# A change to a kernel

A Trainium2 kernel in raw Bass. Each change is traced through the code before it is run; then its result is given, and at the end why.

## The kernel

This version passes the check below.

~~~python
from contextlib import ExitStack
import concourse.bass as bass
from concourse import mybir
F32 = mybir.dt.float32
F16 = mybir.dt.float16
U8 = mybir.dt.uint8
ALU = mybir.AluOpType
ACT = mybir.ActivationFunctionType
AX = mybir.AxisListType
P = 128
PSUM_COLS = 512
def conv_preact_kernel(nc, x, w_co, w_ci, bias0, cmask, imask, k_v, k_h, b_h, b_v, w1t, b1,
                       ident, group_avg, pick, x1_sel, out):
    NI, C, H, W = x.shape
    HH = H // 2
    BL = 4
    CH = HH // BL
    SPLIT = k_v.shape[0]
    K = k_v.shape[1]
    PAD = K // 2
    BAND = HH + PAD
    TW = BAND + PAD
    ZW = W + 2
    RING = 4 * BL
    XS = 7
    SB = 12
    SA0 = 8
    SX = CH - SB
    N = 2 * W
    ZS = 64.0
    BIAS = 256
    WS = 512.0
    SUMS = 16
    PAIRS = SPLIT // 2
    DG = 4
    assert 2 * C == P and H == W and CH % 4 == 0 and CH % XS == 0 and CH % DG == 0 and SB % 4 == 0 and SA0 % 4 == 0
    assert SUMS + PAIRS + 2 < CH - 1 and CH - SB <= 18 and CH - SA0 <= 20
    halves = (slice(0, C), slice(C, P))
    s_dram = nc.dram_tensor("s_x1_split", (SPLIT, H, W), F32, kind="Internal").ap()
    d_dram = nc.dram_tensor("s_dw_out", (SPLIT, H, W), F32, kind="Internal").ap()
    skew = nc.dram_tensor("s_taps", (2 * SPLIT, HH, 2 * P + 1), F32, kind="Internal")
    with ExitStack() as ctx:
        def sb(name, shape, dt=F32):
            return ctx.enter_context(nc.sbuf_tensor(name, shape, dt))
        def sem(name):
            return ctx.enter_context(nc.semaphore(name))
        x1 = sb("x1", [P, HH, W])
        xt = sb("xt", [P, XS, BL, W])
        z32 = sb("z32", [P, 2, BL, W])
        zh = sb("zh", [P, RING, ZW], F16)
        zl = sb("zl", [P, RING, ZW], F16)
        xe = sb("xe", [P, W])
        e32 = sb("e32", [P, W])
        eh = sb("eh", [P, ZW], F16)
        el = sb("el", [P, ZW], F16)
        xs = sb("xs", [P, 2, BL, W])
        gt = sb("gt", [P, 2, BL, W])
        toe = sb("toe", [HH, 2 * SPLIT, TW])
        zt = sb("zt", [HH, 4, 2, W])
        pa = sb("pa", [HH, 4, 2, W])
        work = sb("work", [P, 4, 2, W])
        wt = sb("wt", [P, 2, 9, C], F16)
        w1s = sb("w1s", [P, C])
        w1n = sb("w1n", [P, C])
        gavg = sb("gavg", [P, P])
        ones = sb("ones", [P, P])
        pick_sb = sb("pick_sb", [P, SPLIT])
        sel = sb("sel", [P, 2])
        st1 = sb("st1", [P, 2 * CH, 6])
        st2 = sb("st2", [P, 2 * CH, 6])
        mv = sb("mv", [P, 2, 2])
        v = sb("v", [P, 40])
        bcin = sb("bcin", [P, 2 * SPLIT])
        bc = sb("bc", [P, 2 * SPLIT])
        dbias = sb("dbias", [HH, SPLIT, 2])
        m8 = sb("m8", [P, 2], U8)
        bhv = sb("bhv", [1, 2, SPLIT])
        ps = ctx.enter_context(nc.psum_tensor("ps", [P, 8, PSUM_COLS], F32))
        def col(k):
            return v[:, k:k + 1]
        (B0, B1, SOUT, MINV, MAXV, AMAX, RAMAX, CM, IM, M1, R1, NB1, RS2, SH2, BU, T0, T1,
         PW) = range(18)
        (MU, DM, SQ, VE, R0, NT), (MU2, DM2, SQ2, VE2, R02, NT2) = range(18, 24), range(24, 30)
        GATE, GATE2 = 30, 31
        dt_ = work[0:HH]
        def flat(ap):
            return ap.rearrange("p a b -> p (a b)")
        wco_sb = flat(x1[:, 1:4, :])[:, 0:9 * C]
        wci_sb = flat(x1[:, 4:7, :])[:, 0:9 * C].rearrange("p (t c) -> p t c", c=C)
        wsc = flat(x1[:, 7:10, :])[:, 0:9 * C].rearrange("p (t c) -> p t c", c=C)
        rb = x1[:, 10, 0:C]
        idn = x1[0:C, 11, 0:C]
        dia = x1[0:C, 12, 0:C]
        taps = flat(pa[0:2 * SPLIT, 0])[:, 0:2 * P]
        def vsum(c):
            home = (gt[:], work[:])[c // (SPLIT // 2)]
            return home.rearrange("p a b w -> p (a b) w")[:, c % (SPLIT // 2), :]
        first = [xs[:, 0], xs[:, 1], gt[:, 0], gt[:, 1]]
        params_in, taps_in, taps_out, toe_in = map(sem, ("params_in", "taps_in", "taps_out", "toe_in"))
        prep = sem("prep")
        prep_pe = sem("prep_pe")
        x_in = [sem(f"x_in{k}") for k in range(XS)]
        first_in = [sem(f"first_in{k}") for k in range(4)]
        s_in = [sem(f"s_in{k}") for k in range(4)]
        edge_in = [sem(f"edge_in{h}") for h in range(2)]
        edge_zh = [sem(f"edge_zh{h}") for h in range(2)]
        edge_z32 = [sem(f"edge_z32{h}") for h in range(2)]
        edge_zl = [sem(f"edge_zl{h}") for h in range(2)]
        stat_used = sem("stat_used")
        zh_done, z32_done, zl_done = sem("zh_done"), sem("z32_done"), sem("zl_done")
        conv_top, conv_done, evac_done = sem("conv_top"), sem("conv_done"), sem("evac_done")
        st2_done, saved = sem("st2_done"), sem("saved")
        g1_step, g1_mm, g1_pow = sem("g1_step"), sem("g1_mm"), sem("g1_pow")
        g2_step, g2_mm, g2_pow = sem("g2_step"), sem("g2_mm"), sem("g2_pow")
        zt_in = [sem(f"zt_in{k}") for k in range(4)]
        znorm, va_done = sem("znorm"), sem("va_done")
        pa_done, vb_done, dw_done = sem("pa_done"), sem("vb_done"), sem("dw_done")
        d_out = [sem(f"d_out{k}") for k in range(4)]
        d_in = [sem(f"d_in{k}") for k in range(CH // DG)]
        r_in = [sem(f"r_in{k}") for k in range(4)]
        mix_done = sem("mix_done")
        gelu_done, sum_done = sem("gelu_done"), sem("sum_done")
        o_out = [sem(f"o_out{k}") for k in range(4)]
        CV0, EV0, ZL0 = 3, 7, 2
        G1_STEPS, G1_MMS = 11, 2
        G2_STEPS, G2_MMS = 15, 4
        QS = SPLIT // 4
        XU = CH // XS
        OU = CH // 4
        block = ctx.enter_context(nc.Block())
        def images(eng, phase, between):
            phase(-1, False, True, True)
            with eng.Fori(0, NI - 2) as n:
                between(n, True, True)
                phase(n, True, True, True)
            between(NI - 2, True, False)
            phase(NI - 2, True, True, False)
            between(NI - 1, False, False)
            phase(NI - 1, True, False, False)
        def last(n):
            return isinstance(n, int) and n == NI - 1
        def conv_bank(c):
            return 2 * (c % 2)
        def mix_bank(n, j):
            return 4 + 2 * (j % 2) if last(n) else 4
        def result(j):
            if j % 4 < 2:
                return gt[:, j % 2]
            return work[:, 2 * (j % 2):2 * (j % 2) + 2].rearrange("p a b w -> p (a b) w")
        def early(m):
            return SA0 if isinstance(m, int) and m == 1 else SB
        def stats_home(m, k):
            return first[k % 4 if k < early(m) else k % 2]
        def stats_sem(m, k):
            return s_in[k % 4 if k < early(m) else k % 2]
        def stats_count(m, k):
            e = early(m)
            use = k // 4 if k < e else e // 4 + (k - e) // 2
            b = k % 4 if k < e else k % 2
            if isinstance(m, int) and m == 1:
                return 32 * (use + 1)
            per = SB // 4 + (SX // 2 if b < 2 else 0)
            before = SA0 // 4 + ((CH - SA0) // 2 if b < 2 else 0)
            return 32 * (before + per * (m - 2) + use + 1)
        def ring(c):
            return slice(BL * (c % 4), BL * (c % 4) + BL)
        both = (0, 1)
        def load_stats(eng, m, k, hs):
            e = early(m)
            if k < 4:
                eng.wait_ge(stat_used, m * CH + 3)
            else:
                eng.wait_ge(stat_used, m * CH + k - (4 if k < e + 2 else 2) + 4)
            for h in hs:
                r = HH * h + BL * k
                eng.dma_start(stats_home(m, k)[halves[h]], x[m][:, r:r + BL, :]).then_inc(stats_sem(m, k), 16)
        def load_x(eng, m, c, hs):
            eng.wait_ge(evac_done, m * CH + c + 1)
            for h in hs:
                r = HH * h + BL * c
                eng.dma_start(xt[halves[h], c % XS], x[m][:, r:r + BL, :]).then_inc(x_in[c % XS], 16)
        @block.sync
        def _(sp):
            def store(n, j):
                sp.wait_ge(sum_done, n * CH + j + 2)
                for h, half in enumerate(halves):
                    r = HH * h + BL * j
                    sp.dma_start(out[n][:, r:r + BL, :], result(j)[half]).then_inc(o_out[j % 4], 16)
            def save(m, c, k):
                sp.wait_ge(evac_done, m * CH + c + k + EV0)
                for h in range(2):
                    r = HH * h + BL * c
                    sp.dma_start(s_dram[:, r:r + BL * k, :], x1[C * h:C * h + SPLIT, BL * c:BL * (c + k), :]
                                 ).then_inc(saved, 16)
            def load_edge(m, h):
                sp.wait_ge(edge_z32[h], m)
                r = HH - h
                sp.dma_start(xe[halves[h], :], x[m][:, r, :]).then_inc(edge_in[h], 16)
            def load_first(t, u):
                k = 4 * t + u
                if not (isinstance(t, int) and t == 0):
                    sp.wait_ge(stat_used, k)
                for h, half in enumerate(halves):
                    sp.dma_start(first[u][half], x[0][:, bass.ds(HH * h + k * BL, BL), :]
                                 ).then_inc(first_in[u], 16)
            for u in range(4):
                load_first(0, u)
            for half in halves:
                masks = [m.bitcast(U8).rearrange("a c -> c a") for m in (cmask, imask)]
                for dst, src in ((wco_sb[half], w_co), (wci_sb[half], w_ci), (v[half, B0:B0 + 1], bias0),
                                 (v[half, B1:B1 + 1], b1), (m8[half, 0:1], masks[0]),
                                 (m8[half, 1:2], masks[1])):
                    sp.dma_start(dst, src).then_inc(params_in, 16)
            sp.dma_start(idn, ident).then_inc(params_in, 16)
            sp.dma_start(gavg[:], group_avg).then_inc(params_in, 16)
            sp.dma_start(pick_sb[:], pick).then_inc(params_in, 16)
            sp.dma_start(sel[:], x1_sel).then_inc(params_in, 16)
            sp.dma_start(bhv[:, 0, :], b_h).then_inc(params_in, 16)
            sp.dma_start(bhv[:, 1, :], b_v).then_inc(params_in, 16)
            sp.wait_ge(prep, 1)
            off = HH - 1
            sp.dma_start(taps[0:SPLIT, off:off + K], k_v).then_inc(taps_in, 16)
            sp.dma_start(taps[SPLIT:2 * SPLIT, off:off + K], k_h).then_inc(taps_in, 16)
            for half in halves:
                sp.dma_start(w1s[half, :], w1t).then_inc(taps_in, 16)
            with sp.Fori(1, CH // 4) as t:
                for u in range(4):
                    load_first(t, u)
            load_edge(0, 1)
            for c in range(6):
                load_x(sp, 0, c, both)
            load_edge(0, 0)
            for k in range(SA0 + 1):
                load_stats(sp, 1, k, both)
            def skew_out():
                sp.wait_ge(taps_in, 64)
                sp.dma_start(skew.ap()[:, :, 0:2 * P],
                             taps.rearrange("f (a k) -> f a k", a=1).broadcast_to([2 * SPLIT, HH, 2 * P])
                             ).then_inc(taps_out, 16)
            def toe_back():
                sp.wait_ge(taps_out, 16)
                sp.dma_start(toe[:], bass.AP(skew, off, [[2 * P, HH], [HH * (2 * P + 1), 2 * SPLIT], [1, TW]])
                             ).then_inc(toe_in, 16)
            def phase(n, mix, conv, stats):
                m = n + 1
                ahead = SB if mix else SA0
                for j in range(CH):
                    if mix:
                        store(n, j)
                    if conv:
                        if j + 6 < CH:
                            load_x(sp, m, j + 6, both)
                        elif stats:
                            if j + 6 == CH:
                                load_edge(m + 1, 1)
                            load_x(sp, m + 1, j + 6 - CH, both)
                            if j == CH - 1:
                                load_edge(m + 1, 0)
                    if stats and j + ahead + 1 < CH:
                        load_stats(sp, m + 1, j + ahead + 1, both)
                    if conv and j == CH - 1:
                        save(m, j - 1, 1)
                        save(m, j, 1)
                    elif conv and j and j % 2 == 0:
                        save(m, j - 2, 2)
                    if not mix and j == 1:
                        skew_out()
                    if not mix and j == 3:
                        toe_back()
            def between(n, conv, stats):
                if stats:
                    for k in range(2):
                        load_stats(sp, n + 2, k, both)
                    for u in (0, 1):
                        sp.wait_ge(o_out[u], 1 + 32 * OU * n)
                    for k in range(2, 4):
                        load_stats(sp, n + 2, k, both)
                sp.wait_ge(saved, (n + 1) * 16 * (CH + 2))
                def load_plane(c):
                    sp.dma_start(zt[:, c % 4], s_dram[c:c + 1].rearrange("a (m p) w -> p (a m) w", m=2)
                                 ).then_inc(zt_in[c % 4], 16)
                for c in range(4):
                    load_plane(c)
                for c in range(SPLIT - 4):
                    sp.wait_ge(va_done, n * SPLIT + c + 1)
                    load_plane(c + 4)
                    if stats and c + 4 < SB + 1:
                        load_stats(sp, n + 2, c + 4, both)
            images(sp, phase, between)
            for u in range(4):
                sp.wait_ge(o_out[u], 1 + 32 * OU * NI)
        @block.gpsimd
        def _(pool):
            def power(step, count, ve, r0, done):
                pool.wait_ge(step, count)
                nc.gpsimd.tensor_tensor(col(r0), col(ve), col(PW), ALU.pow).then_inc(done, 1)
            def rest(m, c):
                big = m * CH + c
                pool.wait_ge(conv_top, big + 1)
                pool.wait_ge(zh_done, big + 1)
                pool.wait_ge(z32_done, big + 1)
                nc.gpsimd.tensor_tensor(zl[:, ring(c), 1:W + 1], z32[:, c % 2], zh[:, ring(c), 1:W + 1],
                                        ALU.subtract).then_inc(zl_done, 1)
            power(g1_step, 5, VE, R0, g1_pow)
            rest(0, 0)
            rest(0, 1)
            rest(0, 2)
            def phase(n, mix, conv, stats):
                m = n + 1
                for j in range(CH):
                    if conv and j + 3 < CH:
                        rest(m, j + 3)
                    if stats and j == CH - 4:
                        power(g1_step, G1_STEPS * (n + 2) + 5, VE, R0, g1_pow)
                    if stats and j + 3 >= CH:
                        rest(m + 1, j + 3 - CH)
            def between(n, conv, stats):
                power(g2_step, G2_STEPS * n + 7, VE2, R02, g2_pow)
            images(pool, phase, between)
        @block.scalar
        def _(act):
            def norm(m, c):
                big = m * CH + c
                act.wait_ge(x_in[c % XS], 32 * (XU * m + c // XS + 1))
                act.wait_ge(conv_top, big + 1)
                if c == 0:
                    act.wait_ge(g1_step, G1_STEPS * (m + 1))
                nc.scalar.activation(zh[:, ring(c), 1:W + 1], xt[:, c % XS], ACT.Identity,
                                     bias=col(NB1), scale=col(R1)).then_inc(zh_done, 1)
                act.wait_ge(zl_done, big + 1)
                nc.scalar.activation(z32[:, c % 2], xt[:, c % XS], ACT.Identity,
                                     bias=col(NB1), scale=col(R1)).then_inc(z32_done, 1)
            def norm_edge(m, h):
                half = halves[h]
                act.wait_ge(edge_in[h], 16 * (m + 1))
                act.wait_ge(edge_zl[h], m)
                if h == 0:
                    act.wait_ge(conv_done, m * CH + CV0)
                nc.scalar.activation(eh[half, 1:W + 1], xe[half, :], ACT.Identity,
                                     bias=v[half, NB1:NB1 + 1], scale=v[half, R1:R1 + 1]).then_inc(edge_zh[h], 1)
                nc.scalar.activation(e32[half, :], xe[half, :], ACT.Identity,
                                     bias=v[half, NB1:NB1 + 1], scale=v[half, R1:R1 + 1]).then_inc(edge_z32[h], 1)
            norm(0, 0)
            norm_edge(0, 1)
            norm(0, 1)
            norm(0, 2)
            def load_d(q):
                k = DG * BL
                for h in range(2):
                    r = HH * h + k * q
                    act.dma_start(x1[C * h:C * h + SPLIT, k * q:k * q + k, :], d_dram[:, r:r + k, :]
                                 ).then_inc(d_in[q], 16)
            def restore(n, j):
                act.wait_ge(mix_done, n * CH + j + 1)
                if j >= 4:
                    act.wait_ge(sum_done, n * CH + j - 2)
                for h in range(2):
                    r = HH * h + BL * j
                    act.dma_start(x1[C * h:C * h + SPLIT, BL * j:BL * j + BL, :], s_dram[:, r:r + BL, :]
                                 ).then_inc(r_in[j % 4], 16)
            def phase(n, mix, conv, stats):
                m = n + 1
                def gelu(j):
                    restore(n, j)
                    if stats and j < 2:
                        act.wait_ge(stat_used, (m + 1) * CH + SB + 3)
                    act.wait_ge(o_out[j % 4], 1 + 32 * (OU * n + j // 4))
                    g, b = result(j), mix_bank(n, j)
                    nc.scalar.activation(flat(g[:, 0:2]), ps[:, b, 0:N], ACT.Gelu, bias=col(BU), scale=1.0)
                    for h in range(2):
                        ins = nc.scalar.activation(flat(g[halves[h], 2:4]), ps[halves[1 - h], b + 1, 0:N],
                                                   ACT.Gelu, bias=v[halves[h], BU:BU + 1], scale=1.0)
                    ins.then_inc(gelu_done, 1)
                if mix:
                    gelu(0)
                for j in range(CH):
                    if conv:
                        if j + 3 < CH:
                            norm(m, j + 3)
                        elif stats:
                            norm(m + 1, j + 3 - CH)
                            if j + 3 == CH:
                                norm_edge(m + 1, 1)
                        if j == 4:
                            norm_edge(m, 0)
                    if mix:
                        if j % DG == 0 and j // DG + 2 < CH // DG:
                            load_d(j // DG + 2)
                        if j + 1 < CH:
                            gelu(j + 1)
            def between(n, conv, stats):
                act.wait_ge(g2_step, G2_STEPS * (n + 1))
                def plane_norm(c):
                    act.wait_ge(zt_in[c % 4], 16 * (QS * n + c // 4 + 1))
                    nc.scalar.activation(zt[:, c % 4], zt[:, c % 4], ACT.Identity, bias=bc[0:HH, c + SPLIT:c + SPLIT + 1],
                                         scale=bc[0:HH, c:c + 1]).then_inc(znorm, 1)
                def plane_turn(c):
                    act.wait_ge(va_done, n * SPLIT + c + 1)
                    act.wait_ge(vb_done, n * SPLIT + c + 1)
                    nc.scalar.copy(flat(pa[:, c % 4]), ps[0:HH, 4 + c % 2, 0:N]).then_inc(pa_done, 1)
                def store_plane(c):
                    act.wait_ge(dw_done, n * SPLIT + c + 3)
                    act.dma_start(d_dram[c:c + 1].rearrange("a (m p) w -> p (a m) w", m=2), dt_[:, c % 4]
                                  ).then_inc(d_out[c % 4], 16)
                for c in range(3):
                    plane_norm(c)
                for c in range(SPLIT):
                    plane_turn(c)
                    if c + 3 < SPLIT:
                        plane_norm(c + 3)
                    if c >= 3:
                        store_plane(c - 3)
                for c in range(SPLIT - 3, SPLIT):
                    store_plane(c)
                for u in range(4):
                    act.wait_ge(d_out[u], 1 + (n + 1) * 16 * QS)
                for q in range(2):
                    load_d(q)
            images(act, phase, between)
        @block.tensor
        def _(pe):
            convs, tails, mixes = (pe.alloc_register(name) for name in ("convs", "tails", "mixes"))
            pe.reg_mov(convs, EV0 - 1)
            pe.reg_mov(tails, ZL0 + 2)
            pe.reg_mov(mixes, 1)
            def turn(count, most):
                return pe.snap(count, min_val=0, max_val=most)
            def wait_turn(sem, at, count, step=1):
                pe.wait_ge(sem, at)
                pe.reg_add(count, count, step)
            pe.wait_ge(prep, 8)
            nc.tensor.matmul(ps[:, 7, 0:C], ones[0:C, :], dia, start=True, stop=True).then_inc(prep_pe, 1)
            def group(step, count, mm, out_col, rhs):
                pe.wait_ge(step, count)
                nc.tensor.matmul(ps[:, 7, out_col:out_col + 1], gavg[:], rhs, start=True, stop=True).then_inc(mm, 1)
            def tile_of(h, g):
                return halves[h if g == 0 else 1 - h]
            TILES = ((0, 0), (1, 0), (0, 1), (1, 1))
            def pieces(c, h, g, ky):
                got = []
                for e in range(2):
                    i = BL * c + 2 * g + ky - 1 + e
                    if i in (-1, HH):
                        if (i == -1) == (h == 1):
                            got.append((True, 0, 1, e))
                    elif got and not got[-1][0] and got[-1][1] + 1 == i % RING:
                        got[-1] = (False, got[-1][1], 2, 0)
                    else:
                        got.append((False, i % RING, 1, e))
                return got
            def conv_chunk(m, c):
                big = m * CH + c
                at = turn(convs, NI * CH + EV0)
                pe.wait_ge(zh_done, big + 1)
                pe.wait_ge(zl_done, big + 1 + ZL0)
                if c in (0, CH - 1):
                    pe.wait_ge(edge_zl[c == 0], m + 1)
                wait_turn(evac_done, at, convs)
                terms = ((0, zh, eh), (1, zh, eh), (0, zl, el))
                rows = (1, 0, 2) if c % 4 == 0 else (0, 1, 2)
                late = []
                for q, ky in enumerate(rows):
                    if q == 2 and c < CH - 1:
                        at = turn(tails, NI * CH + ZL0 + 2)
                        pe.wait_ge(zh_done, big + 2)
                        wait_turn(zl_done, at, tails, 2 if c == CH - 2 else 1)
                    for t, (hl, zz, ee) in enumerate(terms):
                        for kx in range(3):
                            for h, g in TILES:
                                for edge, row, nr, e in pieces(c, h, g, ky):
                                    if edge:
                                        late.append((hl, ee, ky, kx, h, g, e))
                                        continue
                                    ins = nc.tensor.matmul(
                                        ps[tile_of(h, g), conv_bank(c) + g, e * W:(e + nr) * W],
                                        wt[halves[h], hl, 3 * ky + kx, :], zz[halves[h], row:row + nr, kx:kx + W],
                                        start=(q == 0 and t == 0 and kx == 0), stop=(q == 2 and t == 2 and kx == 2),
                                        skip_group_check=True)
                    if ky == 0:
                        ins.then_inc(conv_top, 1)
                for hl, ee, ky, kx, h, g, e in late:
                    ins = nc.tensor.matmul(ps[tile_of(h, g), conv_bank(c) + g, e * W:(e + 1) * W],
                                           wt[halves[h], hl, 3 * ky + kx, :], ee[halves[h], kx:kx + W],
                                           start=False, stop=True, skip_group_check=True)
                ins.then_inc(conv_done, 1)
            def mix_chunk(n, j):
                at = turn(mixes, NI * CH + 1)
                pe.wait_ge(d_in[j // DG], 32 * (n + 1))
                if last(n):
                    pe.wait_ge(gelu_done, n * CH + j + (0 if j >= 2 else 1))
                else:
                    wait_turn(gelu_done, at, mixes)
                for h, g in TILES:
                    r = BL * j + 2 * g
                    ins = nc.tensor.matmul(ps[tile_of(h, g), mix_bank(n, j) + g, 0:N], w1n[halves[h], :],
                                           x1[halves[h], r:r + 2, :], start=True, stop=True)
                ins.then_inc(mix_done, 1)
            group(g1_step, 1, g1_mm, 0, mv[:, 0, 0:1])
            group(g1_step, 4, g1_mm, 1, col(VE))
            conv_chunk(0, 0)
            def column_sums(k):
                if k == 0:
                    pe.wait_ge(toe_in, 16)
                if k >= 2:
                    pe.wait_ge(prep, 12 + k - 1)
                for e in range(2):
                    o = ps[0:HH, 4 + k % 2, e * H:(e + 1) * H]
                    nc.tensor.matmul(o[:, 0:BAND], ones[0:HH, 0:HH], toe[:, 2 * k + e, PAD:TW], start=(e == 0),
                                     stop=False, skip_group_check=True)
                    ins = nc.tensor.matmul(o[:, H - BAND:H], ones[0:HH, 0:HH], toe[:, 2 * k + e, 0:BAND],
                                           start=False, stop=(e == 1), skip_group_check=True)
                ins.then_inc(prep_pe, 1)
            def filter_bias(k):
                pe.wait_ge(prep, 12 + k + 1)
                for c in (2 * k, 2 * k + 1):
                    for m in range(2):
                        ins = nc.tensor.matmul(ps[0:HH, 6, BIAS + 2 * c + m:BIAS + 2 * c + m + 1],
                                               vsum(c)[0:1, m * HH:(m + 1) * HH], ones[0:1, 0:1],
                                               start=True, stop=True)
                if k == PAIRS - 1:
                    ins.then_inc(prep_pe, 1)
            def phase(n, mix, conv, stats):
                m = n + 1
                if not mix:
                    conv_chunk(m, 1)
                if mix:
                    for j in range(3):
                        mix_chunk(n, j)
                for j in range(CH):
                    if conv and j + 2 < CH:
                        conv_chunk(m, j + 2)
                    if mix and j + 3 < CH:
                        mix_chunk(n, j + 3)
                    if stats and j == CH - 8:
                        group(g1_step, G1_STEPS * (m + 1) + 1, g1_mm, 0, mv[:, 0, 0:1])
                    if stats and j == CH - 7:
                        group(g1_step, G1_STEPS * (m + 1) + 4, g1_mm, 1, col(VE))
                    if stats and j == CH - 1:
                        conv_chunk(m + 1, 0)
                    if not mix:
                        if SUMS <= j < SUMS + PAIRS:
                            column_sums(j - SUMS)
                        if SUMS + 2 <= j < SUMS + 2 + PAIRS:
                            filter_bias(j - SUMS - 2)
            def between(n, conv, stats):
                if conv:
                    conv_chunk(n + 1, 1)
                group(g2_step, G2_STEPS * n + 2, g2_mm, 2, mv[:, 1, 0:1])
                group(g2_step, G2_STEPS * n + 5, g2_mm, 3, col(VE2))
                pe.wait_ge(g2_step, G2_STEPS * n + 13)
                nc.tensor.matmul(ps[:, 7, 8:8 + 2 * SPLIT], ones[:], bcin[:], start=True, stop=True
                                 ).then_inc(g2_mm, 1)
                for half in halves:
                    ins = nc.tensor.matmul(ps[half, 7, 4:5], w1s[half, :], v[half, SH2:SH2 + 1], start=True, stop=True)
                ins.then_inc(g2_mm, 1)
                def filtered(o, planes, band):
                    for m in range(2):
                        nc.tensor.matmul(o[:, m * H:m * H + BAND], planes[0][:, m * HH:(m + 1) * HH],
                                         band[:, PAD:TW], start=(m == 0), stop=False, skip_group_check=True)
                        ins = nc.tensor.matmul(o[:, m * H + H - BAND:m * H + H], planes[1][:, m * HH:(m + 1) * HH],
                                               band[:, 0:BAND], start=False, stop=(m == 1), skip_group_check=True)
                    return ins
                def vertical(c):
                    pe.wait_ge(znorm, n * SPLIT + c + 1)
                    pe.wait_ge(pa_done, n * SPLIT + c + 3)
                    filtered(ps[0:HH, 4 + c % 2, :], [zt[:, c % 4, k] for k in range(2)], toe[:, c, :]
                             ).then_inc(va_done, 1)
                def horizontal(c):
                    pe.wait_ge(pa_done, n * SPLIT + c + 5)
                    pe.wait_ge(dw_done, n * SPLIT + c + 1)
                    filtered(ps[0:HH, 6 + c % 2, :], [pa[:, c % 4, k] for k in range(2)], toe[:, c + SPLIT, :]
                             ).then_inc(vb_done, 1)
                vertical(0)
                vertical(1)
                for c in range(SPLIT):
                    if c + 2 < SPLIT:
                        vertical(c + 2)
                    horizontal(c)
            images(pe, phase, between)
        @block.vector
        def _(dve):
            dve_ = nc.vector
            def chunk_stats(m, k):
                dve.wait_ge(stats_sem(m, k), stats_count(m, k))
                half_stats(k, stats_home(m, k))
            def half_stats(k, chunk):
                for r in range(2):
                    ins = dve_.bn_stats(st1[:, bass.ds(2 * k + r, 1), :].rearrange("p a s -> p (a s)"),
                                        chunk[:, 2 * r:2 * r + 2, :])
                ins.then_inc(stat_used, 1)
            def first_stats(t):
                for u in range(4):
                    dve.wait_ge(first_in[u], 32 * (t + 1))
                    half_stats(4 * t + u, first[u])
            def step(ins):
                at[0] += 1
                ins.then_inc(prep, 1)
                dve.wait_ge(prep, at[0])
            at = [0]
            ahead = [(stat_used, 3), (zl_done, ZL0), (conv_top, CV0), (conv_done, CV0), (evac_done, EV0), (vb_done, 4), (pa_done, 4),
                     (dw_done, 2), (gelu_done, 1), (sum_done, 1)] + [(q, 1) for q in d_out + o_out]
            for k, (q, start) in enumerate(ahead):
                dve_.memset(bcin[:, k:k + 1], 0.0).then_inc(q, start)
            dve_.memset(ones[:], 1.0)
            dve_.memset(v[:, PW:PW + 1], -0.5)
            for zz in (zh, zl):
                dve_.memset(zz[:], 0.0)
            for ee in (eh, el):
                dve_.memset(ee[:], 0.0)
            step(dve_.memset(taps, 0.0))
            with dve.Fori(0, 2) as t:
                first_stats(t)
            dve.wait_ge(params_in, 16 * 18)
            dve_.tensor_reduce(col(MAXV), wco_sb, AX.X, ALU.max)
            dve_.tensor_copy(v[:, CM:CM + 2], m8[:])
            step(dve_.tensor_reduce(col(MINV), wco_sb, AX.X, ALU.min))
            step(dve_.tensor_scalar(col(MINV), col(MINV), -1.0, 1e-30, ALU.mult, ALU.max))
            step(dve_.tensor_tensor(col(AMAX), col(MAXV), col(MINV), ALU.max))
            dve_.tensor_scalar(col(SOUT), col(AMAX), 1.0 / (WS * ZS), None, ALU.mult)
            step(dve_.reciprocal(col(RAMAX), col(AMAX)))
            step(dve_.tensor_scalar(col(RAMAX), col(RAMAX), col(CM), WS, ALU.mult, ALU.mult))
            dve_.tensor_scalar(col(B0), col(B0), col(CM), None, ALU.mult)
            step(dve_.tensor_scalar(dia, idn, v[0:C, RAMAX:RAMAX + 1], None, ALU.mult))
            first_stats(2)
            step(dve_.tensor_scalar(wsc, wci_sb, col(IM), None, ALU.mult))
            dve.wait_ge(prep_pe, 1)
            step(dve_.tensor_copy(rb, ps[:, 7, 0:C]))
            step(dve_.tensor_tensor(wsc, wsc, rb.rearrange("p (a c) -> p a c", a=1).broadcast_to([P, 9, C]), ALU.mult))
            first_stats(3)
            step(dve_.tensor_copy(wt[:, 0], wsc))
            step(dve_.tensor_tensor(wt[:, 1], wsc, wt[:, 0], ALU.subtract))
            assert at[0] == 12, at
            first_stats(4)
            first_stats(5)
            first_stats(6)
            def spread(link, mm, count, src, b, mu, dm, sq, ve):
                dve.wait_ge(mm, count)
                dve_.tensor_copy(col(mu), ps[:, 7, b:b + 1])
                link(dve_.tensor_tensor(col(dm), src[:, 0:1], ps[:, 7, b:b + 1], ALU.subtract))
                link(dve_.tensor_tensor(col(sq), col(dm), col(dm), ALU.mult))
                return dve_.tensor_tensor(col(ve), src[:, 1:2], col(sq), ALU.add)
            def newton(link, ve, r0, nt):
                link(dve_.tensor_tensor(col(nt), col(r0), col(r0), ALU.mult))
                link(dve_.tensor_tensor(col(nt), col(nt), col(ve), ALU.mult))
                link(dve_.tensor_scalar(col(nt), col(nt), -0.5, 1.5, ALU.mult, ALU.add))
                link(dve_.tensor_tensor(col(r0), col(r0), col(nt), ALU.mult))
            def gn1(m, stage):
                base = G1_STEPS * m
                done = [(0, 1, 4, 5, 9)[stage]]
                def link(ins):
                    done[0] += 1
                    ins.then_inc(g1_step, 1)
                    dve.wait_ge(g1_step, base + done[0])
                if stage == 0:
                    dve.wait_ge(stat_used, 3 + (m + 1) * CH)
                    dve_.memset(col(GATE), 0.0)
                    dve_.bn_aggr(mv[:, 0, :], st1[:]).then_inc(g1_step, 1)
                elif stage == 1:
                    spread(link, g1_mm, G1_MMS * m + 1, mv[:, 0, :], 0, MU, DM, SQ, VE).then_inc(g1_step, 1)
                    dve.wait_ge(g1_step, base + 4)
                elif stage == 2:
                    dve.wait_ge(g1_mm, G1_MMS * m + 2)
                    link(dve_.tensor_scalar(col(VE), ps[:, 7, 1:2], 1e-5, None, ALU.add))
                elif stage == 3:
                    dve.wait_ge(g1_pow, m + 1)
                    newton(link, VE, R0, NT)
                else:
                    dve.wait_ge(z32_done, m * CH)
                    dve_.tensor_copy(col(M1), col(MU))
                    link(dve_.tensor_scalar(col(R1), col(R0), ZS, None, ALU.mult))
                    link(dve_.scalar_tensor_tensor(col(NB1), col(MU), -1.0, col(R1), ALU.mult, ALU.mult))
                    assert done[0] == G1_STEPS
            def rest_edge(m, h):
                half = halves[h]
                dve.wait_ge(edge_zh[h], m + 1)
                dve.wait_ge(edge_z32[h], m + 1)
                dve_.tensor_tensor(el[half, 1:W + 1], e32[half, :], eh[half, 1:W + 1], ALU.subtract
                                   ).then_inc(edge_zl[h], 1)
            for stage in range(5):
                gn1(0, stage)
            rest_edge(0, 1)
            for k in range(SA0):
                chunk_stats(1, k)
            def phase(n, mix, conv, stats):
                m = n + 1
                ahead = SB if mix else SA0
                def add(j):
                    dve.wait_ge(gelu_done, n * CH + j + 2)
                    dve.wait_ge(r_in[j % 4], 32 * (OU * n + j // 4 + 1))
                    dve_.scalar_tensor_tensor(result(j), result(j), col(B0), x1[:, BL * j:BL * j + BL, :],
                                              ALU.add, ALU.add).then_inc(sum_done, 1)
                def conv_out(j):
                    if mix:
                        dve.wait_ge(sum_done, n * CH + j + 2)
                    dve.wait_ge(conv_done, m * CH + j + 1 + CV0)
                    b, r = conv_bank(j), BL * j
                    dve_.scalar_tensor_tensor(flat(x1[:, r:r + 2, :]), ps[:, b, 0:N], col(SOUT),
                                              flat(xt[:, j % XS, 0:2, :]), ALU.mult, ALU.add)
                    for h, half in enumerate(halves):
                        ins = dve_.scalar_tensor_tensor(flat(x1[half, r + 2:r + 4, :]), ps[halves[1 - h], b + 1, 0:N],
                                                        v[half, SOUT:SOUT + 1], flat(xt[half, j % XS, 2:4, :]),
                                                        ALU.mult, ALU.add)
                    ins.then_inc(evac_done, 1)
                def x1_stats(j):
                    dve.wait_ge(evac_done, m * CH + j + 1 + EV0)
                    for r in range(2):
                        ins = dve_.bn_stats(st2[:, 2 * j + r, :], x1[:, BL * j + 2 * r:BL * j + 2 * r + 2, :])
                    if j == CH - 1:
                        ins.then_inc(st2_done, 1)
                if mix:
                    add(0)
                for j in range(CH):
                    if conv:
                        conv_out(j)
                        x1_stats(j)
                        if stats and j + 3 == CH:
                            rest_edge(m + 1, 1)
                        if j == 4:
                            rest_edge(m, 0)
                    if mix and j + 1 < CH:
                        add(j + 1)
                    if stats and j + ahead < CH:
                        chunk_stats(m + 1, j + ahead)
                    if stats:
                        at = {CH - 8: [0], CH - 7: [1], CH - 6: [2], CH - 4: [3, 4]}
                        for stage in at.get(j, []):
                            gn1(m + 1, stage)
                    if not mix:
                        k = j - SUMS - 1
                        if 0 <= k < PAIRS:
                            dve.wait_ge(prep_pe, 2 + k)
                            for e in range(2):
                                c = 2 * k + e
                                ins = dve_.tensor_scalar(vsum(c)[0:1], ps[0:1, 4 + k % 2, e * H:(e + 1) * H],
                                                         bhv[:, 0, c:c + 1], bhv[:, 1, c:c + 1], ALU.mult, ALU.add)
                            ins.then_inc(prep, 1)
                        if k == PAIRS + 1:
                            dve.wait_ge(prep_pe, 2 + PAIRS)
                            dve_.tensor_copy(dbias[:].rearrange("p c m -> p (c m)"), ps[0:HH, 6, BIAS:BIAS + 2 * SPLIT])
            def between(n, conv, stats):
                base = G2_STEPS * n
                done = [0]
                def link(ins):
                    done[0] += 1
                    ins.then_inc(g2_step, 1)
                    dve.wait_ge(g2_step, base + done[0])
                dve.wait_ge(st2_done, n + 1)
                dve_.memset(col(GATE2), 0.0)
                link(dve_.bn_aggr(mv[:, 1, :], st2[:]))
                link(dve_.tensor_tensor(mv[:, 1, 0:1], mv[:, 1, 0:1], col(B0), ALU.add))
                link(spread(link, g2_mm, G2_MMS * n + 1, mv[:, 1, :], 2, MU2, DM2, SQ2, VE2))
                link(dve_.tensor_tensor(col(T0), col(B0), col(MU2), ALU.subtract))
                dve.wait_ge(g2_mm, G2_MMS * n + 2)
                link(dve_.tensor_scalar(col(VE2), ps[:, 7, 3:4], 1e-5, None, ALU.add))
                dve.wait_ge(g2_pow, n + 1)
                newton(link, VE2, R02, NT2)
                link(dve_.tensor_tensor(col(T1), col(T0), col(R02), ALU.mult))
                dve_.tensor_scalar(bcin[:, 0:SPLIT], pick_sb[:], col(R02), None, ALU.mult)
                dve_.tensor_scalar(bcin[:, SPLIT:2 * SPLIT], pick_sb[:], col(T1), None, ALU.mult)
                dve_.tensor_tensor(col(SH2), col(T1), sel[:, 1:2], ALU.mult)
                link(dve_.scalar_tensor_tensor(col(RS2), col(R02), sel[:, 1:2], sel[:, 0:1], ALU.mult, ALU.add))
                link(dve_.tensor_scalar(w1n[:], w1s[:], col(RS2), None, ALU.mult))
                dve.wait_ge(g2_mm, G2_MMS * n + 4)
                dve_.tensor_tensor(col(BU), ps[:, 7, 4:5], col(B1), ALU.add)
                dve_.tensor_copy(bc[:], ps[:, 7, 8:8 + 2 * SPLIT]).then_inc(g2_step, 1)
                assert done[0] + 1 == G2_STEPS, done
                def plane_out(c):
                    dve.wait_ge(vb_done, n * SPLIT + c + 5)
                    dve.wait_ge(d_out[c % 4], 1 + 16 * (QS * n + c // 4))
                    bias = dbias[:, c, :].rearrange("p (m a) -> p m a", a=1)
                    dve_.tensor_tensor(dt_[:, c % 4], ps[0:HH, 6 + c % 2, 0:N].rearrange("p (m w) -> p m w", m=2),
                                       bias.broadcast_to([HH, 2, W]), ALU.add).then_inc(dw_done, 1)
                if stats:
                    for k in range(4):
                        chunk_stats(n + 2, k)
                for u in (2, 3):
                    dve.wait_ge(o_out[u], 1 + 32 * OU * n)
                for c in range(SPLIT):
                    plane_out(c)
                    if stats and c + 4 < SB:
                        chunk_stats(n + 2, c + 4)
            images(dve, phase, between)
def kernel(**inputs):
    import numpy as _np
    import concourse.bacc as _bacc
    from concourse.bass_utils import run_bass_kernel_spmd as _run
    x = _np.ascontiguousarray(inputs["x"])
    w = _np.asarray(inputs["L0_conv_weight"])
    C = w.shape[0]
    split, taps = inputs["L1_conv_w_1xk"].shape[0], inputs["L1_conv_w_1xk"].shape[3]
    ch = _np.arange(2 * C) % C
    sel = (ch < split)
    arrays = {
        "x": x,
        "w_co": w.reshape(C, -1),
        "w_ci": w.transpose(1, 2, 3, 0).reshape(C, -1, C),
        "bias0": inputs["L0_conv_bias"].reshape(C, 1),
        "cmask": _np.asarray(inputs["L0_conv_channel_mask"]).view(_np.int32).reshape(1, -1),
        "imask": _np.asarray(inputs["L0_conv_input_channel_mask"]).view(_np.int32).reshape(1, -1),
        "k_v": inputs["L1_conv_w_kx1"].reshape(split, taps)[:, ::-1],
        "k_h": inputs["L1_conv_w_1xk"].reshape(split, taps)[:, ::-1],
        "b_h": inputs["L1_conv_b_1xk"].reshape(1, split),
        "b_v": inputs["L1_conv_b_kx1"].reshape(1, split),
        "w1t": inputs["L1_conv_w1"].reshape(C, C).T,
        "b1": inputs["L1_conv_b1"].reshape(C, 1),
        "ident": _np.eye(C, dtype=_np.float32),
        "group_avg": (0.25 * (ch[:, None] // 2 == ch[None, :] // 2)).astype(_np.float32),
        "pick": _np.eye(2 * C, split, dtype=_np.float32),
        "x1_sel": _np.stack([sel, ~sel], 1).astype(_np.float32),
    }
    arrays = {k: _np.ascontiguousarray(a) for k, a in arrays.items()}
    nc = _bacc.Bacc("TRN2", target_bir_lowering=False, num_devices=1)
    args = [nc.dram_tensor(f"in_{k}", a.shape, mybir.dt.from_np(a.dtype), kind="ExternalInput").ap()
            for k, a in arrays.items()]
    args.append(nc.dram_tensor("out_y", x.shape, F32, kind="ExternalOutput").ap())
    conv_preact_kernel(nc, *args)
    r = _run(nc, [{f"in_{k}": a for k, a in arrays.items()}], core_ids=[0])
    return r.results[0]["out_y"]
~~~

## The check

Each version is built for the chip and then run in the instruction-level simulator with its race detector on. The run must end, and the outputs must be finite and agree with the reference within bounds. A version can fail by a data race, a semaphore race, a deadlock, NaN or inf, wrong values, a read of memory that it has not written, or a refusal by the build. The simulator fills memory that was never written with NaN and refuses most reads of bytes that still belong to an earlier tile.

## Change 1, to the kernel above

~~~diff
--- before.py
+++ after.py
@@ -192,6 +192,20 @@
                     r = HH * h + BL * c
                     sp.dma_start(s_dram[:, r:r + BL * k, :], x1[C * h:C * h + SPLIT, BL * c:BL * (c + k), :]
                                  ).then_inc(saved, 16)
+            def load_d(q):
+                k = DG * BL
+                for h in range(2):
+                    r = HH * h + k * q
+                    sp.dma_start(x1[C * h:C * h + SPLIT, k * q:k * q + k, :], d_dram[:, r:r + k, :]
+                                 ).then_inc(d_in[q], 16)
+            def restore(n, j):
+                sp.wait_ge(mix_done, n * CH + j + 1)
+                if j >= 4:
+                    sp.wait_ge(sum_done, n * CH + j - 2)
+                for h in range(2):
+                    r = HH * h + BL * j
+                    sp.dma_start(x1[C * h:C * h + SPLIT, BL * j:BL * j + BL, :], s_dram[:, r:r + BL, :]
+                                 ).then_inc(r_in[j % 4], 16)
             def load_edge(m, h):
                 sp.wait_ge(edge_z32[h], m)
                 r = HH - h
@@ -244,16 +258,23 @@
             def phase(n, mix, conv, stats):
                 m = n + 1
                 ahead = SB if mix else SA0
+                if mix:
+                    for j in range(2):
+                        restore(n, j)
                 for j in range(CH):
+                    if mix and j + 2 < CH:
+                        restore(n, j + 2)
                     if mix:
                         store(n, j)
+                        if j % DG == 0 and j // DG + 2 < CH // DG:
+                            load_d(j // DG + 2)
                     if conv:
                         if j + 6 < CH:
-                            load_x(sp, m, j + 6, both)
+                            load_x(sp, m, j + 6, (0,))
                         elif stats:
                             if j + 6 == CH:
                                 load_edge(m + 1, 1)
-                            load_x(sp, m + 1, j + 6 - CH, both)
+                            load_x(sp, m + 1, j + 6 - CH, (0,))
                             if j == CH - 1:
                                 load_edge(m + 1, 0)
                     if stats and j + ahead + 1 < CH:
@@ -286,6 +307,10 @@
                     load_plane(c + 4)
                     if stats and c + 4 < SB + 1:
                         load_stats(sp, n + 2, c + 4, both)
+                for u in range(4):
+                    sp.wait_ge(d_out[u], 1 + (n + 1) * 16 * QS)
+                for q in range(2):
+                    load_d(q)
             images(sp, phase, between)
             for u in range(4):
                 sp.wait_ge(o_out[u], 1 + 32 * OU * NI)
@@ -344,24 +369,10 @@
             norm_edge(0, 1)
             norm(0, 1)
             norm(0, 2)
-            def load_d(q):
-                k = DG * BL
-                for h in range(2):
-                    r = HH * h + k * q
-                    act.dma_start(x1[C * h:C * h + SPLIT, k * q:k * q + k, :], d_dram[:, r:r + k, :]
-                                 ).then_inc(d_in[q], 16)
-            def restore(n, j):
-                act.wait_ge(mix_done, n * CH + j + 1)
-                if j >= 4:
-                    act.wait_ge(sum_done, n * CH + j - 2)
-                for h in range(2):
-                    r = HH * h + BL * j
-                    act.dma_start(x1[C * h:C * h + SPLIT, BL * j:BL * j + BL, :], s_dram[:, r:r + BL, :]
-                                 ).then_inc(r_in[j % 4], 16)
             def phase(n, mix, conv, stats):
                 m = n + 1
                 def gelu(j):
-                    restore(n, j)
+                    act.wait_ge(mix_done, n * CH + j + 1)
                     if stats and j < 2:
                         act.wait_ge(stat_used, (m + 1) * CH + SB + 3)
                     act.wait_ge(o_out[j % 4], 1 + 32 * (OU * n + j // 4))
@@ -383,9 +394,11 @@
                                 norm_edge(m + 1, 1)
                         if j == 4:
                             norm_edge(m, 0)
+                    if conv and j + 6 < CH:
+                        load_x(act, m, j + 6, (1,))
+                    elif conv and stats:
+                        load_x(act, m + 1, j + 6 - CH, (1,))
                     if mix:
-                        if j % DG == 0 and j // DG + 2 < CH // DG:
-                            load_d(j // DG + 2)
                         if j + 1 < CH:
                             gelu(j + 1)
             def between(n, conv, stats):
@@ -412,10 +425,6 @@
                         store_plane(c - 3)
                 for c in range(SPLIT - 3, SPLIT):
                     store_plane(c)
-                for u in range(4):
-                    act.wait_ge(d_out[u], 1 + (n + 1) * 16 * QS)
-                for q in range(2):
-                    load_d(q)
             images(act, phase, between)
         @block.tensor
         def _(pe):
~~~

### Trace

**Step 1. Hunks in order.**
- sync: adds `load_d(q)` (reads d_dram, writes x1 split partitions, increments d_in[q]) and `restore(n, j)` (waits mix_done and sum_done, reads s_dram, writes x1, increments r_in[j%4]).
- sync `phase`: restore 0 and 1 before the loop, j+2 inside ahead of `store`; `load_d(j//DG+2)` after it; `load_x` keeps half 0 only.
- sync `between`: d_out waits and `load_d(0)`, `load_d(1)` at the end.
- scalar: both helpers leave; `gelu` keeps the mix_done wait and loses the sum_done wait.
- scalar `phase`: half 1 of `load_x` after the norms; `load_d` leaves.
- scalar `between`: d_out waits and both loads leave.

**Step 2. Sizes.** CH must divide by 7 and by 4, and 2W must fit a 512-column bank. The image size is not printed; CH=28, W=224 fits and is used here. Then XU=4 and OU=7. `SUMS + PAIRS + 2 < CH - 1` allows SPLIT up to 16. The stats loads in `between` must reach k=12 in a loop of SPLIT-4 trips, which fits SPLIT=16.

**Step 3. Are all xt chunks loaded once per half?** The preamble loads chunks 0..5 of image 0 with `both`. In `phase`, sync loads (0,) and scalar (1,) for m, j+6 when j<22, else m+1, j-22 under `stats`. The scalar conditions, `conv and j + 6 < CH` and `elif conv and stats`, match the nested sync ones. In phase NI-2, stats is False and neither queue loads a further image. Each chunk gives x_in 16+16, and `norm` waits 32*(XU*m + c//XS + 1).

**Step 4. Can one half's next increment stand in for a missing one?** Chunk c+7 shares x_in[c%7]. Both queues first wait `evac_done, m*CH + c + 1`; with the 7 initial counts, chunk 7 waits for value 8, which is evacuation of chunk 0. That followed conv_done(0), hence zl_done, hence z32_done, hence the x_in wait for all 32. So no later increment can be issued early. The same chain shows that both activations and `conv_out` have finished reading the xt slot before the scalar-queue DMA overwrites it. DMAs from the two queues share the 16 DMA engines with no ordering claim, and none is needed: the wait is for the full total.

**Step 5. Does the scalar queue block itself on evac_done?** At iteration j it waits for evac(m,j-1) before gelu(j+1). `conv_out(j-1)` waits sum_done n*CH+j+1, which with the initial 1 means add(0..j-1). add(j-1) needs gelu(j-1), issued two iterations before, and restore(j-1), at sync iteration j-3. conv(m,j-1) needs normalised rows through j; norms through j+3 are already issued.
- j=0: chunk 6 needs value m*CH+7, the previous image complete; gelu(1) follows.
- j=1: chunk 7 needs evac(m,0), served by add(0), restore(0) and gelu(0).
- j=27: chunk 5 of m+1 needs evac(m,26), with gelu(26) issued at iteration 25.

In phase -1, where mix is False, conv_out has no sum wait; at j=4, `rest_edge(0,0)` follows conv_out(4), so the scalar wait at j=5 for evac(0,4) is met.

**Step 6. Does the sync queue block on its early restores?** The two before the loop need mix_done n*CH+2. mix(1) waits for gelu_done n*CH+2, so gelu(0). gelu(0) waits for stat_used (m+1)*CH+15, twelve stats chunks, whose loads (k up to 12) went out in `between`. Its o_out wait covers stores of the previous image. This start runs.

In the loop, restore(j+2) needs mix(j+2), hence gelu(j+1) and conv(m,j+1). gelu(j+1) at scalar iteration j needs store(j-3), sync iteration j-3; norm(m,j+3), whose chunk was loaded at iteration j-3 by both queues; and evac(m,j-1). conv(m,j+1) needs evac(m,j-1) and rows of j+2, normed at scalar iteration j-1. evac(m,j-1) needs restore(j-1), sync iteration j-3. Nothing asks for something sync issues later in iteration j.

**Step 7. Stats and group statistics in that cycle.** Vector iteration j takes stats chunk j+12, loaded at sync iteration j-1, behind restore(j+1), which needs gelu(j) and conv(m,j), not vector iteration j. `load_stats(j+13)` wants stats j+11, vector iteration j-1, after add(j); restore(j) went out at sync iteration j-2. At j=20..24, gn1 stage 1 (vector 21) needs the tensor queue past mix(23), hence gelu(22), behind scalar's evac(m,20): already done. Stage 2 needs gelu(23), behind evac(m,21): done in iteration 21. Stage 4 at j=24 needs norm(m,27), scalar iteration 24, behind evac(m,22) only. At j=25 the scalar queue needs edge 1, loaded at sync iteration 22. No cycle forms.

**Step 8. r_in and x1 around restore.** restore(j') with j'>=4 waits sum_done n*CH+j'-2, so adds 0..j'-4 are done and r_in[j'%4] has been consumed. For j'<4 only mix_done remains; mix(n,0) follows g2, which follows st2_done, which follows add(27) of the previous image on the vector queue. Every x1 overwrite follows its mix read by mix_done. conv_out(m,j) follows add(j), which waited r_in. save(m,j-2,2) overwrites s_dram rows only after evac(m,j-1), hence after restore(j-1) had landed.

**Step 9. Who replaces the removed scalar waits?**
- sum_done in gelu: result(j) reuses slot j-4. The line `act.wait_ge(o_out[j % 4], 1 + 32 * (OU * n + j // 4))` waits for store(j-4), itself behind add(j-4).
- d_out before gelu(2) and gelu(3) write `work`, which held dt_: gelu waits mix_done, mix waits d_in[0], and sync issues load_d(0) only after all four d_out waits. Semaphore edges carry this all the way.
- Next image's `store_plane` overwriting d_dram: the last load_d(6) completed before mix(24), which the scalar queue passed through mix_done.

**Step 10. load_d from sync.** load_d(0) and (1) follow `saved` and d_out waits on that very queue. Plane output follows g2 and st2_done, so the x1 statistics reads are finished. In `phase`, j=0 loads q=2 (rows 32..47), needed by mix(8) in tensor iteration 5; j=16 loads q=6 for mix(24). restore(j+2) touches rows 4j+8..4j+11, disjoint from 4j+32 onward, and conv_out trails further. Each d_in[q] rises 32 per image, as waited. Could the new d_out wait stall sync while stats loads are owed? k=4..12 are all issued before it, and vector takes only k<12 in `between`.

**Step 11. Last image.** conv is False; mix(j) for j>=2 waits gelu_done n*CH+j. restore(j+2) then asks for gelu(0..j), which needs stores no later than j-4. The final stores are unaffected.

**Step 12. Legality.** Plain same-dtype copies may be issued from SP or ACT. `load_x` takes the queue as an argument. The dynamic x[m] address on the scalar queue is new; the sync queue builds the same address in its loop, and how registers are allocated is not printed.

**Step 13. Weighing.** No fault was found. The riskiest access is gelu writing `work` without its own d_out wait, closed by `pe.wait_ge(d_in[j // DG], 32 * (n + 1))` behind sync's d_out waits. The riskiest ordering is sync's restore(j+2) ahead of store(j), which closes because gelu(j+1) needs only store(j-3). The forecast is a pass, with residual risk in a missed queue cycle.

Verdict before the run: it passes the check (chance of passing: 87 in 100).

### Result

The version passed the check. It also gave the right result on a Trainium2 chip.

## Why change 1 passed

A near version read memory that it had not written, or went out of bounds:

~~~text
RuntimeError: Attempt to read data for psum tensor ps (id: 1) accessed memory that's partially uninitialized
~~~

From that version to this one:

~~~diff
--- before.py
+++ after.py
@@ -373,4 +373,5 @@
                 m = n + 1
                 def gelu(j):
+                    act.wait_ge(mix_done, n * CH + j + 1)
                     if stats and j < 2:
                         act.wait_ge(stat_used, (m + 1) * CH + SB + 3)
~~~

The easiest break was the PSUM read in `gelu`. Before the change, `restore(n, j)` ran first on the scalar queue, and its `act.wait_ge(mix_done, n * CH + j + 1)` also protected the activations that followed. Moving `restore` to sync takes that wait off the scalar queue. This version puts the same wait at the head of `gelu`.

The near version differs by that line alone. What remains there, `stat_used` and `o_out[j % 4]`, orders input statistics and output stores, not the matmuls of `mix_chunk`. So `gelu` could read banks 4 and 5 before the mix wrote them.

The asserts and the bank size leave CH = 28, hence HH = 112. Before the first mix, the printed writes to those banks (`column_sums`, `vertical`) go to `ps[0:HH, ...]`. Partitions 112 to 127 are unwritten, while `gelu` reads all 128. That fits "partially uninitialized" for `ps`; the message names no instruction, so the first `gelu` is the likely reader.

The deciding rule comes from the code: a reader must wait on its producer's completion. The message shows the breach. The same wait also carries sync's `d_out` waits, through `d_in` and the mix, to the `gelu` writes into `work`. The near version on a chip: not run.

The trace in hindsight. Step 1 saw that `gelu` "keeps the mix_done wait", and steps 9 and 13 used it for `work` and DRAM reuse. None asked what it protects in PSUM, the risk the near run exposed.

Step 7: "load_stats(j+13) wants stats j+11" is false at j=0. There k=13 is below 14, so the wait is 13 above the base; less 3 initial counts that is ten chunks, the last being 9. "Loaded at sync iteration j-1" also fails at j=0: chunk 12 is loaded in `between`, as step 6 says.

Step 7: "behind evac(m,22) only" is false. Before `norm(m,27)`, `gelu(24)` in scalar iteration 23 also waits `mix_done` n*CH+25, and the norm's second half waits `zl_done`.

Step 12 left register allocation for `x[m]` on the scalar queue open; the build and both runs settle it for this kernel. They also ended the doubt about a missed queue cycle.

To carry over. When a helper that begins with a wait moves to another queue, list every later instruction on the old queue that relied on that wait, PSUM reads included, and check that an equal wait, or one that carries the same order through other semaphores, remains before each.
